# A change to a kernel

A Trainium2 kernel in raw Bass. Each change is traced through the code before it is run; then its result is given, and at the end why.

## The inputs

From the reference program:

~~~python
kernel_name = 'mk_recurrent_d1_jaxref_r8_89405d'
_drawn_inputs = setup_inputs
def setup_inputs(seed: int=0):
    np.random.seed(seed)
    _w = jnp.asarray
    def _L0_attn_setup():
        import jax, jax.numpy as jnp
        import numpy as np
        D = 128
        H = 16
        DH = D // H
        key = jax.random.key(seed)
        ks = jax.random.split(key, 7)
        s = 0.02
        return {'z': jax.random.normal(ks[0], (8, 128, D), dtype=jnp.float32), 'ln_w': jnp.ones((D,), dtype=jnp.float32), 'ln_b': jnp.zeros((D,), dtype=jnp.float32), 'W_qkv': jax.random.normal(ks[1], (D, 3 * D), dtype=jnp.float32) * s, 'b_qkv': jnp.zeros((3 * D,), dtype=jnp.float32), 'W_proj': jax.random.normal(ks[2], (D, D), dtype=jnp.float32) * s, 'b_proj': jnp.zeros((D,), dtype=jnp.float32)}
    _L0_attn_in = _L0_attn_setup()
    def _L0_ffn_setup():
        import jax, jax.numpy as jnp
        import numpy as np
        from jax import lax
        D = 128
        H = 512
        E = 8
        TOPK = 2
        key = jax.random.key(seed)
        ks = jax.random.split(key, 7)
        s = 0.02
        return {'x': jax.random.normal(ks[0], (2, 256, D), dtype=jnp.float32), 'W1': jax.random.normal(ks[1], (E, D, H), dtype=jnp.float32) * s, 'b1': jnp.zeros((E, H), dtype=jnp.float32), 'W2': jax.random.normal(ks[2], (E, H, D), dtype=jnp.float32) * s, 'b2': jnp.zeros((E, D), dtype=jnp.float32), 'Wr': jax.random.normal(ks[3], (D, E), dtype=jnp.float32) * s, 'br': jnp.zeros((E,), dtype=jnp.float32)}
    _L0_ffn_in = _L0_ffn_setup()
    _d = {'L0_attn_z': _L0_attn_in['z'], 'L0_attn_ln_w': _L0_attn_in['ln_w'], 'L0_attn_ln_b': _L0_attn_in['ln_b'], 'L0_attn_W_qkv': _L0_attn_in['W_qkv'], 'L0_attn_b_qkv': _L0_attn_in['b_qkv'], 'L0_attn_W_proj': _L0_attn_in['W_proj'], 'L0_attn_b_proj': _L0_attn_in['b_proj'], 'L0_ffn_W1': _L0_ffn_in['W1'], 'L0_ffn_b1': _L0_ffn_in['b1'], 'L0_ffn_W2': _L0_ffn_in['W2'], 'L0_ffn_b2': _L0_ffn_in['b2'], 'L0_ffn_Wr': _L0_ffn_in['Wr'], 'L0_ffn_br': _L0_ffn_in['br']}
    _x0 = _d['L0_attn_z']
    _d['L0_attn_z'] = jax.random.normal(jax.random.fold_in(jax.random.key(seed), 1), (4, 1024, 128), dtype=_x0.dtype)
    del _x0
    return _d
def setup_inputs(seed=0):
    import zlib
    import numpy as np
    out = dict(_drawn_inputs(seed))
    spreads = {'L0_attn_ln_w': (1.0, 0.6),
     'L0_attn_ln_b': (0.0, 0.8),
     'L0_attn_b_qkv': (0.0, 0.8),
     'L0_attn_b_proj': (0.0, 0.8),
     'L0_ffn_b1': (0.0, 0.8),
     'L0_ffn_b2': (0.0, 0.1),
     'L0_ffn_br': (0.0, 0.1)}
    factors = {'L0_attn_W_qkv': 8.0, 'L0_attn_W_proj': 8.0, 'L0_ffn_W1': 2.961, 'L0_ffn_W2': 2.671}
    for name, (base, spread) in spreads.items():
        noise = np.random.default_rng([zlib.crc32(name.encode()), seed]).standard_normal(out[name].shape)
        drawn = base * np.exp(spread * noise) if base else spread * noise
        out[name] = jnp.asarray(drawn.astype(out[name].dtype))
    for name, factor in factors.items():
        out[name] = (out[name] * factor).astype(out[name].dtype)
    return out
~~~

## The kernel

This version passes the check below. Parts that the changes do not touch are left out, as marked.

~~~python
from contextlib import ExitStack
import concourse.bass as bass
from concourse import mybir
ALU = mybir.AluOpType
ACT = mybir.ActivationFunctionType
AX = mybir.AxisListType
F32 = mybir.dt.float32
F32R = mybir.dt.float32r
BF16 = mybir.dt.bfloat16
I32 = mybir.dt.int32
P = 128
TG = 512
TT = TG // P
# ... lines 14 to 38 left out
def attention_and_experts(nc, x, ln_w, ln_b, w_qkv, b_qkv, w_proj, b_proj, w1, b1, w2, b2, w_r, b_r, out):
    B, N, D = x.shape
# ... lines 41 to 44 left out
    NG = B * N // TG
    HC = HID // P
    HT = E * HC
    KT = N // P
# ... lines 49 to 75 left out
    with ExitStack() as ctx:
# ... lines 77 to 80 left out
        xh = sb("xn_t_hi", [P, NG, TG], F32R)
        xl = sb("xn_t_lo", [P, NG, TG], F32R)
# ... lines 83 to 108 left out
        xz = fs("xz", [P, TT, D])
        xnT = fs("xn_t", [P, TG])
# ... lines 111 to 119 left out
        nwt = fs("newton", [P, 7, TT])
# ... lines 121 to 124 left out
        wT = xnT[0:TT * E, 0:P]
# ... lines 126 to 146 left out
        psum = ctx.enter_context(nc.psum_tensor("psum", [P, 8 * TG], F32))
        bank = [psum[:, i * TG:(i + 1) * TG] for i in range(8)]
        b5, b6, b7 = bank[5], bank[4], bank[7]
# ... lines 150 to 160 left out
        KT_COPY = 3
# ... lines 162 to 198 left out
        def S(name):
            if name not in sems:
                sems[name] = sem("s_" + name)
            return sems[name]
        s_wbc = [sem(f"s_wbc{e}") for e in range(E)]
        def wait(eng, name, it, per, k):
            if isinstance(it, int):
                if it * per + k > 0:
                    eng.wait_ge(S(name), it * per + k)
            else:
                eng.wait_ge(S(name), it * per + k)
        def raw_slot(n):
            return n if n < RAW + RAW_V else n - RAW - RAW_V
        def raw(n):
            k = raw_slot(n)
            return w_raw[:, k, :] if k < RAW else v_raw[:, (k - RAW) * TG:(k - RAW + 1) * TG]
        def weights_lo(eng, n):
            e = n // 2
            hi, lo = ((w1h, w1l), (w2h, w2l))[n % 2]
            eng.wait_ge(S("w_hi"), n + 1)
            w = HID if n % 2 == 0 else SC * D
            eng.tensor_tensor(lo[:, e, :], raw(n)[:, 0:w], hi[:, e, :].bitcast(F32), ALU.subtract)\
                .then_inc(S("w_lo"), 1)
        def G(t, g):
            return t[:, g, :] if isinstance(g, int) else t[:, bass.ds(g, 1), :].rearrange("p a t -> p (a t)")
        def project_bank(g):
            return bank[5 + 2 * (g % 2)]
        def y_bank(g):
            return bank[2 if g == NG - 1 else 6]
        def split(i):
            return i % HC < SC
        def nth(i):
            return (i // HC) * SC + min(i % HC, SC)
        def by_vector(i):
            return i % HC == 0
        def hl_done(eng, g, i):
            if i < 0:
                g, i = g - 1, i + HT
            if g < 0:
                return
            if by_vector(i):
                eng.wait_ge(S("hl_v"), g * E + i // HC + 1)
            else:
                eng.wait_ge(S("hl_p"), (g * E + i // HC) * (SC - 1) + i % HC)
        def gelu_done(eng, g, i):
            if i < 0:
                g, i = g - 1, i + HT
            if g < 0:
                return
            if split(i):
                eng.wait_ge(S("h32"), g * HS + nth(i) + 1)
            else:
                eng.wait_ge(S("hf"), g * E + i // HC + 1)
        def chunk(j):
# ... lines 253 to 258 stand in the diff
                      ({at: experts(0).get(k, []) for at, k in ahead.items()}, 0))
        def expert_phase(experts, pre, first=None, extra=None, foremost=None):
            full = range(HT)
            extra = extra or {}
            for g in range(NG):
                now = {k: steps for k, steps in experts(g).items() if g or k not in AHEAD.values()}
                plans = [(foremost or {}, g * HT)]
                plans.append((first or {}, 0) if g == 0 else (experts(g - 1), HT))
                plans.append((extra, g * HT))
                if g + 1 < NG:
                    plans.append((pre(g + 1), 0))
                plans.append((now, 0))
                run_slots(full, *plans)
            run_slots(range(LAG), (foremost or {}, NG * HT), (experts(NG - 1), HT), (extra, NG * HT))
        QP_ST = 6 * 16
        def sp_weight(sp, n):
            e, slot = n // 2, raw_slot(n)
            if slot < n:
                sp.wait_ge(S("w_lo"), slot + 1)
            dst = raw(n)
            if n % 2 == 0:
                sp.dma_start(dst, w1[e, :, :]).then_inc(S(f"w_raw{slot}"), 16)
            else:
                sp.dma_start(dst[:, 0:SC * D].rearrange("p (c d) -> p c d", c=SC),
                             w2[e, 0:SC * P, :].rearrange("(c p) d -> p c d", p=P)).then_inc(S(f"w_raw{slot}"), 16)
        def sp_load_x(sp, g):
            wait(sp, "t2", g, 1, 0)
            src = x_g[g] if isinstance(g, int) else x_g[bass.ds(g, 1)].rearrange("a p t d -> (a p) t d")
            sp.dma_start(xz[:, :, :], src).then_inc(S("x"), 16)
        def sp_store_w(sp, g):
            wait(sp, "wT", g, 1, 1)
            dst = w_dram[g] if isinstance(g, int) else w_dram[bass.ds(g, 1)].rearrange("a t e p -> (a t) e p")
            sp.dma_start(dst.rearrange("t e p -> (t e) p"), wT).then_inc(S("w_st"), 16)
        def sp_store_qk(sp, g):
            b, half = g // 2, g % 2
            tokens = slice(half * TG, (half + 1) * TG) if isinstance(g, int) else bass.ds(half * TG, TG)
            def batch(t):
                return t[b] if isinstance(g, int) else t[bass.ds(b, 1)].rearrange("a r i t -> (a r) i t")
            wait(sp, "qp", g, 2, 1)
            dst = batch(q_dram)[:, :, tokens]
            sp.dma_start(dst[:, 0:3, :], qkp[:, 0, :, :]).then_inc(S("qp_st"), 16)
            sp.dma_start(dst[:, 3:5, :], qkp[:, 0, 0:2, :]).then_inc(S("qp_st"), 16)
            sp.dma_start(dst[:, 5:6, :], qkp[:, 0, 0:1, :]).then_inc(S("qp_st"), 16)
            wait(sp, "qp", g, 2, 2)
            dst = batch(k_dram)[:, :, tokens]
            sp.dma_start(dst[:, 0:2, :], qkp[:, 1, 0:2, :]).then_inc(S("qp_st"), 16)
            sp.dma_start(dst[:, 2:4, :], qkp[:, 1, 0:2, :]).then_inc(S("qp_st"), 16)
            sp.dma_start(dst[:, 4:6, :], qkp[:, 1, 0:3:2, :]).then_inc(S("qp_st"), 16)
# ... lines 307 to 470 left out
        def _(pool):
            pool.memset(nwt[:, 3, :], -0.5).then_inc(S("pool"), 1)
# ... lines 473 to 478 left out
            def pre(g):
                def rest(w):
                    def step():
                        wait(pool, ("qf", "kf")[w], g, 1, 1)
                        pool.tensor_tensor(qkf[:, w, :], qkf[:, w, :], qkp[:, w, 0, :], ALU.subtract)\
                            .then_inc(S("r1"), 1)
                    return step
                def third(w):
                    def step():
                        wait(pool, "p1", g, 2, w + 1)
                        pool.tensor_tensor(qkp[:, w, 2, :], qkf[:, w, :], qkp[:, w, 1, :], ALU.subtract)\
# ... lines 490 to 493 left out
            def neg_parts(p):
# ... lines 495 to 502 left out
                ch.mark(pool.tensor_tensor(r, r, part[0], ALU.subtract))
# ... lines 504 to 506 left out
                pool.tensor_tensor(part[2], r, part[1], ALU.subtract).then_inc(S("nmp"), 1)
            def rsqrt(g, k):
                def step():
                    v, r, shift = nwt[:, 0, :], nwt[:, 1, :], nwt[:, 2, :]
                    if k == 1:
# ... lines 512 to 514 left out
                        ch.mark(pool.tensor_tensor(r, v, nwt[:, 3, :], ALU.pow))
                        ch.sync()
                        ch.mark(pool.tensor_tensor(shift, mv[:, :, 0], r, ALU.mult))
                        ch.end()
                        pool.tensor_scalar(nwt[:, 5, :], shift, -1.0, None, ALU.mult).then_inc(S("nwt"), 1)
                    else:
                        ch.mark(pool.tensor_tensor(v, mv[:, :, 1], r, ALU.mult))
                        ch.sync()
                        ch.mark(pool.tensor_tensor(v, v, r, ALU.mult))
# ... lines 524 to 526 left out
                        pool.tensor_tensor(nwt[:, 4, :], v, nwt[:, 3, :], ALU.pow).then_inc(S("nwt"), 1)
                return step
            def experts(g):
# ... lines 530 to 536 left out
                def low_h(i):
                    def step():
# ... lines 539 to 542 left out
                        pool.tensor_tensor(hl[:, (g * HS + j) % HR, :], h32[:, (g * HS + j) % FR, :],
                                           hh[:, (g * HS + j) % HR, :].bitcast(F32), ALU.subtract)\
# ... lines 545 to 559 left out
            def normalise_heads(b):
# ... lines 561 to 563 left out
                pool.wait_ge(S("o_st1"), 64 * ((PB // 2) * (b + 1) - last))
                pool.wait_ge(S(f"r_ld{b}"), 32 * (PB - last))
                for a in range(2):
                    g = 2 * b + a
                    pool.tensor_tensor(heads[rows, g, :], heads[rows, g, :], rden_t[rows, b % 2, a, :], ALU.mult)\
                        .then_inc(S("hn"), 1)
            beside = {EARLY_MIN[p] + 1: [lambda p=p: neg_parts(p)] for p in range(EARLY_PAIRS)}
            for n in range(6):
                beside[4 * n + 3] = [lambda n=n: max_padding(n)]
            beside[30] = [value_ones]
            prepare_first(pre, experts, {11: [padding]})
            expert_phase(experts, pre,
                         extra=beside)
            pool.wait_ge(S("m2"), NG * HT)
            pool.wait_ge(S("acc"), NG * (E - 1))
            for p in range(EARLY_PAIRS, PAIRS):
                g = p - EARLY_PAIRS
                if g < NG:
                    pool.tensor_tensor(y[:, g, :], xh[:, g, :].bitcast(F32), xl[:, g, :].bitcast(F32),
                                       ALU.add).then_inc(S("xf"), 1)
                neg_parts(p)
                if p in (18, 25, PAIRS - 1):
                    normalise_heads((18, 25, PAIRS - 1).index(p))
            normalise_heads(B - 1)
        @block.scalar
        def _(act):
            act.wait_ge(S("cols_t"), 1)
            act.activation(cols[:, 0:NROW], b7[:, 0:NROW], ACT.Copy).then_inc(S("cols"), 1)
            def weights_hi(n, half=None):
                e, slot = n // 2, raw_slot(n)
                hi = (w1h, w2h)[n % 2]
                w = (HID if n % 2 == 0 else SC * D)
                at = slice(0, w) if half is None else slice(half * w // 2, (half + 1) * w // 2)
                if half != 1:
                    act.wait_ge(S(f"w_raw{slot}"), 16 if slot == n else 32)
                i = act.activation(hi[:, e, at], raw(n)[:, at], ACT.Copy)
                if half != 0:
                    i.then_inc(S("w_hi"), 1)
            def pre(g):
                def normalise():
                    wait(act, "nwt", g, 2, 1)
                    for t in range(TT if g else ACT_TILES):
                        i = act.activation(xz[:, t, :], xz[:, t, :], ACT.Identity, scale=nwt[:, 1, t:t + 1],
                                           bias=nwt[:, 5, t:t + 1])
                    i.then_inc(S("xn"), 1)
                def x_t():
                    wait(act, "t1", g, 1, 1)
# ... lines 611 to 618 stand in the diff
                    wait(act, "t2", g, 1, 1)
                    wait(act, "v", g, 1, 0)
                    act.activation(znT[:, :], b6[:, :], ACT.Identity, scale=col(C_LNW), bias=col(C_LNB))\
                        .then_inc(S("znT"), 1)
                def z_scale():
                    wait(act, "nwt", g, 2, 2)
                    wait(act, "t1", g, 1, 1)
                    for t in range(TT):
                        i = act.activation(xz[:, t, :], xz[:, t, :], ACT.Copy, scale=nwt[:, 4, t:t + 1])
                    i.then_inc(S("zn"), 1)
                def qk(w):
                    def step():
                        wait(act, ("q", "k")[w], g, 1, 1)
                        wait(act, "qp", g, 2, w - 1)
                        if w == 0 and g > 1:
                            act.wait_ge(S("gated"), g - 1)
                        bk, bias = ((b5, C_BQ), (b6, C_BK))[w]
                        act.activation(qkf[:, w, :], bk[:, :], ACT.Identity, bias=col(bias))
                        wait(act, "qp_st", g, QP_ST, 0)
                        act.activation(qkp[:, w, 0, :], bk[:, :], ACT.Identity, bias=col(bias))\
                            .then_inc(S(("qf", "kf")[w]), 1)
                    return step
                def tanh():
                    wait(act, "dlt", g, 1, 1)
                    act.activation(rt[:, 1, :, :], rt[:, 0, :, :], ACT.Tanh, scale=0.5).then_inc(S("th"), 1)
                def w_t():
# ... lines 645 to 651 stand in the diff
                        wait(act, "h", g, HT, i + 1)
                        up = bank[i % 2][:, :]
                        if not split(i):
                            wait(act, "m2", g, HT, i + 1 - 2 * HC)
                            act.activation(hf[:, (i // HC) % 2, :], up, ACT.Gelu, bias=col(C_B1 + i))\
                                .then_inc(S("hf"), 1)
                            return
                        j = nth(i)
                        before = chunk(j - HR) if j >= HR else chunk(j - HR + HS) - HT
                        wait(act, "m2", g, HT, before + 1)
                        act.activation(hh[:, (g * HS + j) % HR, :], up, ACT.Gelu, bias=col(C_B1 + i))\
                            .then_inc(S("hh"), 1)
                        hl_done(act, g, chunk(j - FR) if j >= FR else chunk(j - FR + HS) - HT)
                        act.activation(h32[:, (g * HS + j) % FR, :], up, ACT.Gelu, bias=col(C_B1 + i))\
                            .then_inc(S("h32"), 1)
                    return step
                def gate():
                    wait(act, "acc", g, E - 1, E - 1)
                    act.wait_ge(S("qp"), 2 * (g + 2))
                    act.activation(gt, ffn[:, g, :], ACT.Tanh, scale=0.5).then_inc(S("gate"), 1)
                plan = {i: [gelu(i)] for i in range(HT)}
                if g < NG - 1:
                    plan[4 * E + 6] = [gate]
                return plan
            def hi(ns):
                return [lambda n=n: weights_hi(n) for n in ns]
            pieces = {}
            for n in range(6, 2 * E):
# ... lines 680 to 686 stand in the diff
                if p > 1:
                    act.wait_ge(S(f"o_st{p % 2}"), 64 * (p // 2))
                    act.wait_ge(S(f"den{p % 2}"), 16 * (p // 2))
                act.activation(o_sb[:, p % 2, :], o_bank[:, :], ACT.Copy).then_inc(S("oe"), 1)
            for n in range(BLOCKS):
                p, kt = divmod(n, KT)
                for a in range(2):
                    s = 2 * n + a
                    if a == 0 and n >= PR:
                        act.wait_ge(S("PV"), n - PR + 1)
                    act.wait_ge(S("S"), s + 1)
                    act.activation(p_sb[:, n % PR, a, :, :].rearrange("p h t -> p (h t)"), scores_at(s),
                                   ACT.Exp, scale=SCALE).then_inc(S("P"), 1)
                if kt == 1 and p > 0:
                    o_copy(p - 1)
            o_copy(PAIRS - 1)
            act.activation(ffn[:, NG - 1, :], ffn[:, NG - 1, :], ACT.Silu).then_inc(S("silu"), 1)
            act.wait_ge(S("tm"), 1)
            act.activation(msaT[:, 0, :], bank[0][0:2 * DH, :], ACT.Copy).then_inc(S("tmc_a"), 1)
        @block.tensor
        def _(pe):
            pe.wait_ge(S("ident"), 1)
            pe.wait_ge(S("rows"), 6 * 16)
            pe.transpose(b7[:, 0:NROW], rows[0:NROW, :], ident[0:NROW, 0:NROW]).then_inc(S("cols_t"), 1)
            def pre(g):
                def t1():
                    if g == 0:
                        pe.wait_ge(S("xn_v"), 1)
                    else:
                        wait(pe, "xn", g, 1, 1)
                    wait(pe, "wT", g, 1, 0)
                    for t in (range(TT) if g else [*range(ACT_TILES, TT), *range(ACT_TILES)]):
                        if g == 0 and t == 0:
                            pe.wait_ge(S("xn"), 1)
                        m = pe.transpose(b5[:, t * P:(t + 1) * P], xz[:, t, :], ident[:, :])
                    m.then_inc(S("t1"), 1)
                def t2():
                    wait(pe, "zn", g, 1, 1)
                    wait(pe, "vd", g, 1, 0)
                    for t in range(TT):
                        m = pe.transpose(b6[:, t * P:(t + 1) * P], xz[:, t, :], ident[:, :])
                    m.then_inc(S("t2"), 1)
# ... lines 729 to 734 stand in the diff
                                      start=True, stop=True)
                    m.then_inc(S("lg"), 1)
                def qk():
                    wait(pe, "znT", g, 1, 1)
                    wait(pe, "dlt", g, 1, 1)
                    if g == 0:
                        pe.wait_ge(S("wqkv"), 16)
                    pe.matmul(b5[:, :], wqkv_sb[:, 0:D], znT[:, :], start=True, stop=True).then_inc(S("q"), 1)
                    pe.matmul(b6[:, :], wqkv_sb[:, D:2 * D], znT[:, :], start=True, stop=True).then_inc(S("k"), 1)
                def w_t():
                    wait(pe, "w", g, 1, 1)
                    wait(pe, "qf", g, 1, 1)
                    pe.transpose(b5[0:TT * E, 0:P], rt[:, 5, :, :].rearrange("p t e -> p (t e)"), ident[:, :])\
                        .then_inc(S("wt"), 1)
                def v():
                    wait(pe, "kf", g, 1, 1)
                    for t in range(TT):
                        m = pe.matmul(b6[:, t * P:(t + 1) * P], znT[:, t * P:(t + 1) * P], wqkv_sb[:, 2 * D:3 * D],
                                      start=True, stop=True)
                    m.then_inc(S("v"), 1)
                return {9: [t1], 12: [logits], 15: [t2], 18: [qk], 21 if g else 26: [w_t], 25: [v]}
            def experts(g):
# ... lines 757 to 763 stand in the diff
                        e, c = i // HC, i % HC
                        o = bank[i % 2][:, :]
# ... lines 766 to 771 stand in the diff
                    def step():
                        e, c = i // HC, i % HC
                        if c == 0:
                            wait(pe, "stt", g, E, e - 1)
                            if g == 0:
                                pe.wait_ge(S("w_lo"), 2 * e + 2)
                        o = bank[2 + e % 2][:, :]
                        ws = slice(c * D, (c + 1) * D)
                        if not split(i):
                            wait(pe, "hf", g, E, e + 1)
                            if isinstance(g, int) and g == 0 and e == 0:
                                pe.wait_ge(S("w2f"), 16)
                            pe.matmul(o, w2f[:, e, :], hf[:, e % 2, :], start=False, stop=True).then_inc(S("m2"), 1)
                            return
                        j = nth(i)
                        at = (g * HS + j) % HR
                        wait(pe, "hh", g, HS, j + 1)
                        pe.matmul(o, w2l[:, e, ws], hh[:, at, :], start=(c == 0), stop=False)
                        pe.matmul(o, w2h[:, e, ws], hh[:, at, :], start=False, stop=False)
                        hl_done(pe, g, i)
                        pe.matmul(o, w2h[:, e, ws], hl[:, at, :], start=False, stop=False).then_inc(S("m2"), 1)
                    return step
                plan = {i: [up(i)] for i in range(HT)}
                for i in range(HT):
                    plan.setdefault(i + 3, []).append(down(i))
                return plan
            def early_scores(m):
                p, t, c, hh = ALL_SINGLES[m]
                if (t, c, hh) == (0, 0, 1):
                    pe.wait_ge(S(f"mst{p % 2}"), 64 * (p // 2 + 1))
                if m > 1:
                    pe.wait_ge(S("R"), m - 1)
                pe.matmul(early_bank[m % 2][:, :], q_m[:, p % 2, t * P:(t + 1) * P],
                          k_m[:, p % 2, hh, c * TG:(c + 1) * TG], start=True, stop=True).then_inc(S("M"), 1)
            def max_scores(u):
                p, t, c, hh = SINGLES[u]
                if (t, c, hh) == (0, 0, 1):
                    pe.wait_ge(S(f"mst{p % 2}"), 64 * (p // 2 + 1))
                leads = u % TRIO == TRIO - 1 or u == issue_order(range(u - u % TRIO, u - u % TRIO + 2))[0]
                if u < TRIO and leads:
                    pe.wait_ge(S("R"), EARLY)
                    pe.wait_ge(S("vd"), NG)
                elif u >= TRIO and leads:
                    pe.wait_ge(S("R"), EARLY + u - u % TRIO - (0 if u % TRIO == TRIO - 1 else 1))
                rows = slice(HALF * hh, HALF * hh + QROWS)
                pe.matmul(max_bank(u)[:, :], q_m[rows, p % 2, t * P:(t + 1) * P],
                          k_m[rows, p % 2, hh, c * TG:(c + 1) * TG], start=True, stop=True).then_inc(S("M"), 1)
            def scores(s, singles):
                n, a = divmod(s, 2)
                p, kt = divmod(n, KT)
                slot = p % 2
                if s > 1:
                    pe.wait_ge(S("P"), s - 1)
                if (kt, a) == (0, 0):
                    pe.wait_ge(S(f"st{slot}"), 64 * (p // 2 + 1))
                    pe.wait_ge(S(f"m_ld{slot}"), 32 * (p // 2 + 1))
                for hh in range(2):
                    rows = slice(HALF * hh, HALF * hh + SROWS)
                    i = pe.matmul(scores_at(s)[:, hh * TG:(hh + 1) * TG], k_s[rows, slot, kt * P:(kt + 1) * P],
                                  q_s[rows, slot, a * TG:(a + 1) * TG], start=True, stop=True)
                i.then_inc(S("S"), 1)
                for u in issue_order(singles):
                    max_scores(u)
            def first_scores():
                pe.wait_ge(S("h32"), NG * HS)
                pe.wait_ge(S("hf"), NG * E)
                scores(0, ())
            def second_scores():
                pe.wait_ge(S("R"), EARLY)
                pe.wait_ge(S("wT"), NG)
                scores(1, ())
# ... lines 843 to 849 stand in the diff
                b = p // PB
                pe.wait_ge(S("P"), 2 * n + 2)
                if n == 0:
                    pe.wait_ge(S("v_ones"), 1)
                if kt == 0:
                    if p > 0:
                        pe.wait_ge(S("oe"), p)
                    else:
                        pe.wait_ge(S("o_zero"), 1)
                for hh in range(2):
                    for a in range(2):
                        at = VC * (2 * hh + a)
                        i = pe.matmul(o_bank[at:at + VR, :], v_sb[:, b * KT + kt, 2 * (p % PB) + hh, :],
                                      p_sb[:, n % PR, a, hh, :], start=(kt == 0), stop=(kt == KT - 1),
                                      skip_group_check=True)
                i.then_inc(S("PV"), 1)
            def last_out():
                pe.wait_ge(S("oe"), PAIRS)
                for j in range(TT):
                    i = pe.transpose(o_bank[:, j * P:(j + 1) * P], o_sb[:, (PAIRS - 1) % 2, j * P:(j + 1) * P],
                                     ident[:, :])
                i.then_inc(S("ot"), 1)
            def last_turn(a):
                pe.wait_ge(S("od"), 1)
                pe.wait_ge(S("P"), 2 * BLOCKS)
                for j in range(TT):
                    m = pe.transpose(bank[a][0:2 * DH, j * P:(j + 1) * P], msa[:, a, j, :], ident[:, :])
                m.then_inc(S("tm"), 1)
            def project(g):
                if g == 0:
                    pe.wait_ge(S("wp"), 32)
                    pe.wait_ge(S("R"), EARLY + len(SINGLES))
                wait(pe, "hn", 0, 0, g + 1)
                wait(pe, "y", 0, 0, g - 1)
                rows = slice(0, D) if g < BESIDE else slice(0, D - 2 * DH)
                i = pe.matmul(project_bank(g)[:, :], wp_sb[rows, :], heads[rows, g, :], start=g < BESIDE, stop=g < BESIDE)
                if g < BESIDE:
                    i.then_inc(S("tp"), 1)
            def project_x(g):
                wait(pe, "xf", 0, 0, g + 1)
                wait(pe, "y", 0, 0, g - 1)
                pe.matmul(project_bank(g)[:, :], ident[:, :], y[:, g, :], start=True, stop=False)
            def project_last(g):
                pe.wait_ge(S("tmc_a" if g == BESIDE else "tmc"), 1)
                pe.matmul(project_bank(g)[:, :], wp_last[:, :], msaT[:, g - BESIDE, :], start=False, stop=True)\
                    .then_inc(S("tp"), 1)
            def y_turn(g):
# ... lines 897 to 905 left out
            for n in range(BLOCKS):
# ... lines 907 to 909 left out
                ahead = n > KT and kt == KT_COPY
                if n > 0:
                    scores(2 * n, [*halves[0], *halves[1]] if ahead else halves[0])
                for step in ends.get(at, []):
                    step()
                if n == 1:
                    pe.wait_ge(S("stt"), NG * E)
                if n > 0:
                    scores(2 * n + 1, () if ahead else halves[1])
                if n > 1:
                    pv(n - 2)
                for step in ends.get(at + 1, []):
                    step()
            pv(BLOCKS - 2)
            pv(BLOCKS - 1)
            for at in range(2 * (BLOCKS - ENDS_FROM), 4 * BESIDE + 1):
                for step in ends.get(at, []):
                    step()
            project_x(BESIDE)
            last_out()
            project(BESIDE)
            project_x(NG - 1)
            for a in range(2):
                last_turn(a)
            project(NG - 1)
            for step in (project_last, y_turn):
                for g in range(BESIDE, NG):
                    step(g)
        @block.vector
        def _(dve):
            ch = Chain(dve, S("dve_own"))
            def spread(t0, t1):
                def step():
                    for t in range(t0, t1):
                        i = dve.bn_stats(st1[:, t, :], xz[:, t, :])
                    ch.mark(i)
                return step
            def pre(g):
                def moments():
                    ch.sync()
                    wait(dve, "nwt", g, 2, 0)
                    for t in range(TT):
                        i = dve.bn_aggr(mv[:, t, :], st1[:, t, :])
                    i.then_inc(S("mom"), 1)
                def normalise_rest():
                    wait(dve, "nwt", g, 2, 1)
                    for t in range(ACT_TILES, TT):
# ... lines 957 to 967 stand in the diff
                    if g == 0:
                        dve.wait_ge(S("br"), 16)
                    ch.mark(dve.tensor_tensor(lg[:, :, :], b5[:, 0:TT * E].rearrange("p (t e) -> p t e", e=E),
                                              br_bc[:, :].unsqueeze(1).broadcast_to([P, TT, E]), ALU.add))
                    ch.sync()
                    for t in range(TT):
                        i = dve.max(top[:, t, :], lg[:, t, :])
                    ch.mark(i)
                    ch.sync()
                    dve.tensor_tensor(rt[:, 0, :, :], lg[:, :, :], top[:, :, 0:1].broadcast_to([P, TT, E]),
                                      ALU.subtract).then_inc(S("dlt"), 1)
                    ch.mark(dve.tensor_tensor(rt[:, 2, :, :], lg[:, :, :], top[:, :, 1:2].broadcast_to([P, TT, E]),
                                              ALU.is_ge))
                def router_weights():
                    wait(dve, "th", g, 1, 1)
                    ch.mark(dve.tensor_scalar(rt[:, 3, :, :], rt[:, 1, :, :], 1.0, None, ALU.add))
                    ch.mark(dve.tensor_scalar(rt[:, 4, :, :], rt[:, 1, :, :], -1.0, 1.0, ALU.mult, ALU.add))
                    ch.sync()
                    ch.mark(dve.reciprocal(rt[:, 4, :, :], rt[:, 4, :, :]))
                    ch.sync()
                    ch.mark(dve.tensor_tensor(rt[:, 3, :, :], rt[:, 3, :, :], rt[:, 4, :, :], ALU.mult))
                def router_sum():
                    ch.sync()
                    ch.mark(dve.tensor_tensor(rt[:, 3, :, :], rt[:, 3, :, :], rt[:, 2, :, :], ALU.mult))
                    ch.sync()
                    ch.mark(dve.tensor_reduce(rs[:, 0, :], rt[:, 3, :, :], AX.X, ALU.add))
                    ch.sync()
                    ch.mark(dve.reciprocal(rs[:, 1, :], rs[:, 0, :]))
                def router_done():
                    ch.end()
                    wait(dve, "wt", g, 1, 0)
                    dve.tensor_tensor(rt[:, 5, :, :], rt[:, 3, :, :],
                                      rs[:, 1, :].unsqueeze(2).broadcast_to([P, TT, E]), ALU.mult)\
                        .then_inc(S("w"), 1)
                def second(w):
                    def step():
                        wait(dve, "r1", g, 2, w + 1)
                        dve.tensor_copy(qkp[:, w, 1, :], qkf[:, w, :]).then_inc(S("p1"), 1)
                    return step
                def values():
                    wait(dve, "v", g, 1, 1)
                    if g == 0:
                        dve.wait_ge(S("bv"), 16)
                    if g == 2:
                        dve.wait_ge(S("w_lo"), 2 * E)
                    dst = v_sb[:, g * TT:(g + 1) * TT, :, 0:DH] if isinstance(g, int) else \
                        v_sb[:, bass.ds(g * TT, TT), :, 0:DH]
# ... lines 1015 to 1021 stand in the diff
                def low_h(i):
                    def step():
                        j = nth(i)
                        wait(dve, "h32", g, HS, j + 1)
                        before = chunk(j - HR) if j >= HR else chunk(j - HR + HS) - HT
                        wait(dve, "m2", g, HT, before + 1)
                        dve.tensor_tensor(hl[:, (g * HS + j) % HR, :], h32[:, (g * HS + j) % FR, :],
                                          hh[:, (g * HS + j) % HR, :].bitcast(F32), ALU.subtract)\
                            .then_inc(S("hl_v"), 1)
                    return step
                def combine(e):
                    def step():
                        wait(dve, "m2", g, HT, (e + 1) * HC)
                        if isinstance(g, int):
                            dve.wait_ge(s_wbc[e], 16 * (g + 1))
                        else:
                            dve.wait_ge(s_wbc[e], 16 * g + 16)
                        if e == 0:
                            wait(dve, "acc", g, E - 1, 0)
                        if e > 2:
                            wait(dve, "acc", g, E - 1, e - 2)
                        dst = prod[:, e % 2, :] if e else acc[:, :]
                        dve.scalar_tensor_tensor(dst, bank[2 + e % 2][:, :], col(C_B2 + e), wbc[:, e % WBR, :],
                                                 ALU.add, ALU.mult).then_inc(S("stt"), 1)
                    return step
                def total():
                    wait(dve, "stt", g, E, E)
                    wait(dve, "acc", g, E - 1, E - 2)
                    dve.tensor_tensor(G(ffn, g), acc[:, :], prod[:, (E - 1) % 2, :], ALU.add).then_inc(S("acc"), 1)
                def gated():
                    wait(dve, "gate", g, 1, 1)
                    dve.scalar_tensor_tensor(ffn[:, g, :], gt, 1.0, ffn[:, g, :], ALU.add, ALU.mult)\
                        .then_inc(S("gated"), 1)
                plan = {4 * e + 7: [combine(e)] for e in range(E)}
                plan[4 * E + 5] = [total]
                if g < NG - 1:
                    plan[4 * E + 7] = [gated]
                for i in range(HT):
                    if split(i) and by_vector(i):
                        plan.setdefault(i + 1, []).append(low_h(i))
                return plan
            def row_max(units):
                if not units:
                    return
                for u in units:
                    p, t, c, hh = SINGLES[u]
                    if (t, c, hh) == (0, 0, 1):
# ... lines 1069 to 1112 left out
            prepare_first(pre, experts, {9: lo([0]), 13: lo([1]), 14: lo([2]), 17: lo([3]), 27: lo([4]), 29: lo([5])}, AHEAD_V)
            expert_phase(experts, pre, first={2 * (n - 6) + 3: lo([n]) for n in range(6, 2 * E)}, extra=beside, foremost=passes)
# ... lines 1115 to 1120 left out
            def last_head_out():
# ... lines 1122 to 1125 left out
                for hh in range(2):
                    i = dve.tensor_tensor(msa[:, :, :, DH * hh:DH * (hh + 1)], turned[:, hh, :, :, 0:DH],
                                          rden_last[:, hh, :, :].unsqueeze(3).broadcast_to([P, 2, TT, DH]), ALU.mult)
# ... lines 1129 to 1137 left out
            def gate_y(g):
                wait(dve, "gated", 0, 0, g + 1)
                wait(dve, "y", 0, 0, g + 1)
                dve.tensor_tensor(y[:, g, :], y[:, g, :], ffn[:, g, :], ALU.mult).then_inc(S("yg"), 1)
            def sum_gate(g):
# ... lines 1143 to 1147 left out
                dve.scalar_tensor_tensor(y[:, g, :], project_bank(g)[:, :], col(C_BP), ffn[:, g, :],
                                         ALU.add, ALU.mult).then_inc(S("yg"), 1)
            def turn_finish(g):
# ... lines 1151 to 1156 left out
                dve.scalar_tensor_tensor(dst, ffn[:, g, :], 0.5, dst, ALU.mult, ALU.add).then_inc(S("ty"), 1)
            def finish(g):
                wait(dve, "tt", 0, 0, g - BESIDE + 1)
                dst = x_out[:, g, :, :]
                dve.scalar_tensor_tensor(dst, y_bank(g)[:, :].rearrange("p (t d) -> p t d", d=D),
                                         0.5 if g < NG - 1 else 1.0, dst,
                                         ALU.mult, ALU.add).then_inc(S("ty"), 1)
# ... lines 1164 to 1211 left out
~~~

## The check

Each version is built for the chip and then run in the instruction-level simulator with its race detector on. The run must end, and the outputs must be finite and agree with the reference within bounds. A version can fail by a data race, a semaphore race, a deadlock, NaN or inf, wrong values, a read of memory that it has not written, or a refusal by the build. The simulator fills memory that was never written with NaN and refuses most reads of bytes that still belong to an earlier tile.

## Change 1, to the kernel above

~~~diff
--- before.py
+++ after.py
@@ -253,6 +253,8 @@
             return (j // SC) * HC + j % SC
         block = ctx.enter_context(nc.Block())
         AHEAD = {13: 0, 14: 1, 17: 2, 22: 3}
+        AHEAD_PE = {11: 0, 14: 1, 17: 2, 22: 3}
+        AHEAD_ACT = {12: 0, 14: 1, 17: 2, 22: 3}
         AHEAD_V = {15: 0, 16: 1, 20: 2, 22: 3}
         def prepare_first(pre, experts, extra=None, ahead=AHEAD):
             run_slots(range(HT), (pre(0), 0), (extra or {}, 0),
@@ -611,8 +613,12 @@
                     wait(act, "xl", g, 1, 0)
                     wait(act, "lg", g, 1, 0)
                     wait(act, "w_st", g, 16, 0)
-                    act.activation(xnT[:, :], b5[:, :], ACT.Copy).then_inc(S("xnT"), 1)
-                    act.activation(xh[:, g, :], b5[:, :], ACT.Copy).then_inc(S("xh"), 1)
+                    if g == 0:
+                        act.activation(xh[:, g, :], b5[:, :], ACT.Copy).then_inc(S("xh"), 1)
+                        act.activation(xnT[:, :], b5[:, :], ACT.Copy).then_inc(S("xnT"), 1)
+                    else:
+                        act.activation(xnT[:, :], b5[:, :], ACT.Copy).then_inc(S("xnT"), 1)
+                        act.activation(xh[:, g, :], b5[:, :], ACT.Copy).then_inc(S("xh"), 1)
                 def z_t():
                     if isinstance(g, int) and g == 0:
                         act.wait_ge(S("cols"), 1)
@@ -645,7 +651,7 @@
                     wait(act, "wt", g, 1, 1)
                     wait(act, "w_st", g, 16, 0)
                     act.activation(wT, b5[0:TT * E, 0:P], ACT.Copy).then_inc(S("wT"), 1)
-                return {7: [normalise], 10: [x_t], 13: [z_scale], 15: [z_t], 17: [tanh], 19: [qk(0)], 21: [qk(1)], 23 if g else 27: [w_t]}
+                return {7: [normalise], 10: [x_t], 13: [z_scale] if g else [], 15: [z_t], 17: [tanh], 19: [qk(0)], 21: [qk(1)], 23 if g else 27: [w_t]}
             def experts(g):
                 def gelu(i):
                     def step():
@@ -680,7 +686,7 @@
                 at = 1 + 2 * (n - 6)
                 pieces[at] = [lambda n=n: weights_hi(n, 0)]
                 pieces[at + 1] = [lambda n=n: weights_hi(n, 1)]
-            prepare_first(pre, experts, {3: hi([0]), 11: hi([1]), 12: hi(range(2, 4)), 24: hi(range(4, 6))})
+            prepare_first(pre, experts, {3: hi([0]), 11: hi([1]), 13: hi(range(2, 4)), 24: hi(range(4, 6))}, AHEAD_ACT)
             expert_phase(experts, pre, first=pieces)
             def o_copy(p):
                 act.wait_ge(S("PV"), KT * (p + 1))
@@ -729,6 +735,8 @@
                 def logits():
                     wait(pe, "xh", g, 1, 1)
                     if g == 0:
+                        pe.wait_ge(S("xnT"), 1)
+                        pe.wait_ge(S("xl"), 1)
                         pe.wait_ge(S("wr"), 16)
                     for t in range(TT):
                         m = pe.matmul(b5[:, t * E:(t + 1) * E], xnT[:, t * P:(t + 1) * P], wr_sb[:, :],
@@ -757,7 +765,7 @@
                 def up(i):
                     def step():
                         if i == 0:
-                            wait(pe, "xl", g, 1, 1)
+                            wait(pe, "xh", g, 1, 1)
                         if isinstance(g, int) and g == 0 and i % HC == 0:
                             pe.wait_ge(S("w_lo"), 2 * (i // HC) + 1)
                         gelu_done(pe, g, i - 2)
@@ -766,6 +774,8 @@
                         ws = slice(c * P, (c + 1) * P)
                         pe.matmul(o, w1l[:, e, ws], G(xh, g), start=True, stop=False)
                         pe.matmul(o, w1h[:, e, ws], G(xh, g), start=False, stop=False)
+                        if i == 0:
+                            wait(pe, "xl", g, 1, 1)
                         pe.matmul(o, w1h[:, e, ws], G(xl, g), start=False, stop=True).then_inc(S("h"), 1)
                     return step
                 def down(i):
@@ -843,7 +853,7 @@
             beside = {NG * HT: [first_scores], NG * HT + 1: [second_scores]}
             for m in range(EARLY):
                 beside.setdefault(EARLY_AT[m], []).append(lambda m=m: early_scores(m))
-            prepare_first(pre, experts)
+            prepare_first(pre, experts, ahead=AHEAD_PE)
             expert_phase(experts, pre, extra=beside)
             def pv(n):
                 p, kt = divmod(n, KT)
@@ -957,11 +967,17 @@
                         i = dve.tensor_scalar(xz[:, t, :], xz[:, t, :], nwt[:, 1, t:t + 1], nwt[:, 5, t:t + 1],
                                               ALU.mult, ALU.add)
                     i.then_inc(S("xn_v"), 1)
+                def z_scale_first():
+                    wait(dve, "nwt", g, 2, 2)
+                    wait(dve, "t1", g, 1, 1)
+                    for t in range(TT):
+                        i = dve.tensor_scalar(xz[:, t, :], xz[:, t, :], nwt[:, 4, t:t + 1], None, ALU.mult)
+                    i.then_inc(S("zn"), 1)
                 def x_here():
                     wait(dve, "x", g, 16, 16)
                 def low_x():
                     wait(dve, "xh", g, 1, 1)
-                    dve.tensor_tensor(G(xl, g), xnT[:, :], G(xh, g).bitcast(F32), ALU.subtract)\
+                    dve.tensor_tensor(G(xl, g), xnT[:, :] if g else b5[:, :], G(xh, g).bitcast(F32), ALU.subtract)\
                         .then_inc(S("xl"), 1)
                 def router_top():
                     wait(dve, "lg", g, 1, 1)
@@ -1015,7 +1031,7 @@
                     dve.tensor_tensor(dst, b6[:, :].rearrange("p (t h d) -> p t h d", h=H, d=DH),
                                       bv_bc[:, :].rearrange("p (h d) -> p h d", h=H).unsqueeze(1)
                                       .broadcast_to([P, TT, H, DH]), ALU.add).then_inc(S("vd"), 1)
-                return {7: [] if g else [normalise_rest], 0: [x_here, spread(0, 1)], 1: [spread(1, 4)], 3: [moments], 12: [low_x], 15: [router_top],
+                return {7: [] if g else [normalise_rest], 14: [] if g else [z_scale_first], 0: [x_here, spread(0, 1)], 1: [spread(1, 4)], 3: [moments], 12: [low_x], 15: [router_top],
                         17: [router_weights], 18: [router_sum], 19: [router_done],
                         24: [second(0)], 25: [second(1)], 28: [values]}
             def experts(g):
~~~

### Trace

1. Hunks in order.
- H1: new slot maps `AHEAD_PE` (step 0 at slot 11) and `AHEAD_ACT` (step 0 at slot 12); keys 14, 17, 22 unchanged.
- H2: ScalarE `x_t`, g = 0: the `xh` copy now precedes the `xnT` copy; both read `b5`; semaphores `xh`, `xnT`.
- H3: ScalarE drops `z_scale` for g = 0 (`xz`, `zn`).
- H4: `hi(range(2, 4))` moves from slot 12 to 13; ScalarE uses `AHEAD_ACT`, so `gelu(0)` sits at slot 12.
- H5: PE `logits`, g = 0: new waits `xnT >= 1`, `xl >= 1`.
- H6, H7: PE `up(0)` waits on `xh` first, and on `xl` only before the third matmul.
- H8: PE uses `AHEAD_PE`; `up(0)` of g = 0 moves to slot 11, before `logits` at 12.
- H9: VectorE `z_scale_first` scales `xz` and increments `zn`; `low_x` for g = 0 reads `b5` in place of `xnT`.
- H10: `z_scale_first` at slot 14, g = 0 only.

2. Banks. `b5, b6, b7 = bank[5], bank[4], bank[7]`. TG = 512 fp32 is 2 KiB per partition, so `b5` is exactly one bank on all 128 partitions. NG = 4·1024/512 = 8, HC = 4, HT = 32.

3. H2 with H9: accesses of `b5` at g = 0. PE `t1` (slot 9) writes it with four transposes and the last increments `t1` to 1. ScalarE `x_t` (slot 10) waits `t1 >= 1`; its waits on `xl`, `lg`, `w_st` evaluate to 0 and are skipped. It then issues:
- A1: `act.activation(xh[:, g, :], b5[:, :], ACT.Copy).then_inc(S("xh"), 1)`
- A2: `act.activation(xnT[:, :], b5[:, :], ACT.Copy).then_inc(S("xnT"), 1)`

VectorE `low_x` (slot 12) has one wait, `wait(dve, "xh", g, 1, 1)`, which is `xh >= 1`, and then V1: `dve.tensor_tensor(G(xl, g), ... b5[:, :], G(xh, g).bitcast(F32), ALU.subtract)`. V1 is legal: one tensor input in PSUM, one in SBUF, output in SBUF. Its data is written: `t1` precedes A1, and A1 precedes V1.

4. Question: does anything order V1 against A2? `xh` reaches 1 when A1 completes. A2 is the next ScalarE instruction and carries no wait, so it reads all of bank 5 at about that moment. V1 is released by the same increment and also reads all of bank 5.
- A2 before V1 would need VectorE to learn of `xnT >= 1`. `low_x` does not wait on it. The earlier printed VectorE steps wait on `x`, `nwt` and its own chain, none of which follows A2.
- The extras placed before slot 12 are `lo([0])` at slot 9, which waits `w_hi >= 1`. That comes from `hi([0])` at ScalarE slot 3, ahead of `x_t`. `lo([1])` waits `w_hi >= 2`, which does follow A2, but it sits at slot 13, after V1. `AHEAD_V` begins at slot 15.
- V1 before A2 would need a ScalarE wait on `xl >= 1` between A1 and A2. No line stands between them.

The two reads are unordered. The Trainium skill, page "PSUM — Partial Sum Buffer", states that two different engines touching one bank and quadrant at once raise a collision error, a ScalarE read against a VectorE read included, and that colliding readers mostly get wrong data. Here both read the same four quadrants. Before the change V1 read `xnT` in SBUF and ScalarE was the bank's only reader. Finding: a PSUM bank conflict on bank 5 at g = 0.

5. H5: `logits` writes `b5[:, 0:32]` and reads `xnT`. With the swap, `xh >= 1` no longer covers A2, and `pe.wait_ge(S("xnT"), 1)` restores that order. `pe.wait_ge(S("xl"), 1)` puts the write after V1. Both waits hold PE back from the readers; neither orders the readers against each other. For g = 3 the `else` branch and the wait `xh >= 4` are as before, and `low_x` reads `xnT`; g = 7 is alike with `xh >= 8`.

6. H6, H7: `up(0)` matmuls one and two read `xh[g]` after `xh >= g + 1`; matmul three reads `xl[g]` after `xl >= g + 1`. Values are 1, 4 and 8 for g = 0, 3 and 7. Later `up(i)` are issued behind both waits. The write to bank 0 still follows `gelu_done(pe, g, -2)`, which for g = 3 refers to group 2, step 30. The wait inside the accumulation group changes no `start` flag, so the group is intact.

7. H8, deadlock check at PE slot 11: `up(0)` needs `xh >= 1` (ScalarE slot 10), `w_lo >= 1` (VectorE slot 9, needing `w_hi >= 1`) and `xl >= 1` (VectorE slot 12, needing `xh`). None depends on PE past `t1`. `logits` then finds `xnT` and `xl` at 1. No cycle forms.

8. H4: `gelu(0)` at slot 12 waits `h >= 1` from `up(0)`; `before` is negative, so the `m2` wait is skipped. ScalarE then issues `hi(2)`, `hi(3)` at slot 13. VectorE `lo([2])` at slot 14 waits `w_hi >= 3` and `lo([3])` at 17 waits `w_hi >= 4`; both arrive, since `up(0)` needs only VectorE slots up to 12. The order 0, 1, 2, 3 of `w_hi` increments is kept. `gelu(0)` reads `col(C_B1)` ahead of the `cols >= 1` wait in `z_t` at slot 15. The `cols` copy is ScalarE's first instruction, and `xh` and `w_hi` increments from later instructions reach `h >= 1` through PE. The same skill page gives ScalarE's queue as strict FIFO. The old slot 13 was also ahead of 15, so the move adds no new exposure.

9. H3, H9, H10: the removed `z_scale` took the waits `nwt >= 2` and `t1 >= 1`; `z_scale_first` carries both. It rewrites `xz` in place. `t1 >= 1` follows the waits `xn_v >= 1` and `xn >= 1` on PE, so both normalise writes and the transposes' reads are complete. `nwt[:, 4, :]` is written by the second `rsqrt` step, which increments `nwt` to 2. `zn` gets 1 from VectorE at g = 0 and 2 from ScalarE at g = 1. ScalarE's increment follows `t1 >= 2`, which PE issues after `t2` of g = 0 waited `zn >= 1`, so the counts cannot be confused. GpSimd's slot plan for `rsqrt` is left out.

10. Weighing. Steps 5 to 9 close on quoted waits, and no operand is illegal. Step 4 does not close: A2 and V1 read bank 5 from two engines, with no ordering on any schedule, early in g = 0. The remaining doubt is whether the detector counts a read against a read; the hardware rule does. The forecast is a data race reported as a PSUM bank conflict on bank 5.

Verdict before the run: it fails with a data race (chance of passing: 27 in 100).

### Result

The version failed with a data race.

~~~text
PsumBankConflict: PSUM bank conflict (core 0): DVE READ(psum) and the earlier Activation READ(psum) both use PSUM bank 5, partitions 0-31, and nothing orders them: the earlier instruction is Activation instruction #6 and engine DVE is only synchronized with Activation instructions through #5.
Prior Instruction I-2341 : ACT Activation out=[dt.float32@xn_t_set:[[512, 128], [1, 512]]] in=[dt.float32@psum_set+2560:[[4096, 128], [1, 512]], 0, 1, 0] func=ActivationFunctionType.Copy  update:S[s_xnT]++1
Current Instruction I-12494 : DVE TensorTensor wait:S[s_xh]>=1 out=[dt.float32r@xn_t_lo_set:[[4096, 128], [1, 512]]] in=[dt.float32@psum_set+2560:[[4096, 128], [1, 512]], dt.float32@xn_t_hi_set:[[4096, 128], [1, 512]]] op=AluOpType.subtract  update:S[s_xl]++1
~~~

## Trying a fix

Step 4 of the trace found this fault. The message's Activation #6 is A2, which writes `xnT` and updates `s_xnT`; the DVE TensorTensor is V1, which waits only for `s_xh` >= 1 and is thus ordered through Activation #5. Both read bank 5. A wait for `xl` between A1 and A2 orders them.

~~~diff
--- before.py
+++ after.py
@@ -616,4 +616,5 @@
                     if g == 0:
                         act.activation(xh[:, g, :], b5[:, :], ACT.Copy).then_inc(S("xh"), 1)
+                        act.wait_ge(S("xl"), 1)
                         act.activation(xnT[:, :], b5[:, :], ACT.Copy).then_inc(S("xnT"), 1)
                     else:
~~~

V1 increments `xl` on completion, so A2 reads bank 5 only after V1 has finished, and `xh` already orders A1 before V1. The new risk is a cycle: ScalarE now waits at slot 10 for VectorE slot 12. VectorE needs `nwt`, `w_hi` >= 1 from ScalarE slot 3, and `xh` from A1, all issued earlier, so none should form. The moved `z_scale_first` and slots could still hide a second fault in left-out lines, but their quoted waits close. Chance of passing: 87 in 100.

The patched version passed the check.

The run confirms that the wait on `xl` removes the reported conflict and that no deadlock forms; the patched version was not run on a chip. The patch cures the fault. Early `xh` and the read of `b5` in `low_x` stay. At g = 0 it gives up any overlap of the `xnT` copy with `low_x`, and ScalarE's queue waits there. No hunk was tested alone.

## Why change 1 failed

The deciding rule is in the Trainium skill, page "PSUM — Partial Sum Buffer": two engines on one bank and quadrant at once collide, a read against a read included.

In the original kernel `low_x` read `xnT` in SBUF, and the `xh` copy came after the `xnT` copy, so `xh >= g + 1` covered both.

On a chip the same page reports a collision error and mostly wrong data for colliding readers; whether these two reads overlap in time there is not run.

The trace in hindsight. Step 4 decided it, and it also named the order that the patched version supplies, a ScalarE wait on `xl >= 1` between A1 and A2. Step 4's "ScalarE was the bank's only reader" is false as worded: `router_top` on VectorE also reads `b5[:, 0:TT * E]`, protected by `lg >= g + 1`, which before the change followed both ScalarE copies through `xh`. The result settles step 10's doubt: the detector counts a read against a read. Step 2's HC = 4 and HT = 32 were derived from the input shapes, with `HID` and `E` defined in left-out lines; step 9 rested on GpSimd's left-out slot plan. Step 7's "`logits` then finds `xnT` and `xl` at 1" is false as worded for `xnT`: in the failing version `xl >= 1` follows `xh >= 1` and not A2, so `logits` may still have to wait for the `xnT` copy. That copy has no wait of its own there, so step 7's finding of no cycle stands. In the patched version the copy waits for `xl >= 1`, and the run ended without a deadlock. The trace named no second fault, and the last run showed none.

To carry over. When a change moves an engine's read from an SBUF copy to the PSUM bank it came from, or swaps two copies out of one bank, check that waits, direct or through other engines, order the accesses that different engines make to one bank and quadrant, reads included.
